# A change to a kernel

A Trainium2 kernel in raw Bass. Each change is traced through the code before it is run; then its result is given, and at the end why.

## The inputs

From the reference program:

~~~python
kernel_name = 'mk_gnn_ffn_d2_gnn_r8_e9f0b8'
~~~

The reference program's inputs, by name, type and shape:

~~~text
x: float32 [6250, 256]
src: int32 [100000]
dst: int32 [100000]
edge_weight: float32 [100000]
L0_gnn_W1: float32 [256, 256]
L0_gnn_al1: float32 [2, 128]
L0_gnn_ar1: float32 [2, 128]
L0_gnn_b1: float32 [2, 128]
L0_gnn_W2: float32 [256, 256]
L0_gnn_al2: float32 [1, 256]
L0_gnn_ar2: float32 [1, 256]
L0_gnn_b2: float32 [1, 256]
L0_ffn_Wg: float32 [256, 8]
L0_ffn_bg: float32 [8]
L0_ffn_W1: float32 [8, 256, 512]
L0_ffn_b1: float32 [8, 512]
L0_ffn_W2: float32 [8, 512, 256]
L0_ffn_b2: float32 [8, 256]
L1_gnn_W1: float32 [256, 256]
L1_gnn_b1: float32 [256]
L1_gnn_W2: float32 [256, 256]
L1_gnn_b2: float32 [256]
L1_gnn_gamma: float32 [256]
L1_gnn_beta: float32 [256]
L1_ffn_Wr: float32 [256, 8]
L1_ffn_br: float32 [8]
L1_ffn_W1: float32 [8, 256, 512]
L1_ffn_b1: float32 [8, 512]
L1_ffn_W2: float32 [8, 512, 256]
L1_ffn_b2: float32 [8, 256]
L1_ffn_gamma: float32 [256]
L1_ffn_beta: float32 [256]
~~~

## The kernel

This version passes the check below. Parts that the changes do not touch are left out, as marked.

~~~python
import concourse.bass as bass
from concourse import mybir
from contextlib import ExitStack
F32 = mybir.dt.float32
BF16 = mybir.dt.bfloat16
I32 = mybir.dt.int32
I16 = mybir.dt.int16
ALU = mybir.AluOpType
ACT = mybir.ActivationFunctionType
AX = mybir.AxisListType
N, D, E = 6250, 256, 100000
HALVES = D // 128
TILE, GROUP_TILES, WIN = 128, 8, 80
GE = TILE * GROUP_TILES
GROUPS = -(-E // GE)
EP = GROUPS * GE
# ... lines 17 to 23 left out
UNROLL = 8
PAIR_TILES = 2 * GROUP_TILES
MAX_STEPS = GROUPS + -(-NP // WIN)
LOOPS = (GROUPS - 2) // UNROLL
LONG_LOOPS = -(-(MAX_STEPS - 2) // UNROLL)
STEP_TAB = 2 * 96
# ... lines 30 to 41 left out
BIG = 1.0e30
EXPERTS, HID = 8, 512
# ... lines 44 to 46 left out
MAX_BLOCKS = (2 * NP + EXPERTS * (BLOCK - 1)) // BLOCK
# ... lines 48 to 51 left out
class Phase:
# ... lines 53 to 62 left out
    def sb(self, name, shape, dt=F32):
        return self.ctx.enter_context(self.nc.sbuf_tensor(f"{self.name}_{name}", shape, dt))
    def ps(self, name, shape, dt=F32):
        return self.ctx.enter_context(self.nc.psum_tensor(f"{self.name}_ps_{name}", shape, dt))
    def sem(self, name):
        self.sems.append(self.nc.alloc_semaphore(f"{self.name}_s_{name}"))
        return self.sems[-1]
# ... lines 70 to 76 left out
def plan_steps(nc, io, keep, dram):
    with Phase(nc, "plan") as ph:
        per = GROUP_TILES
        dst = ph.sb("dst", [GROUPS, per, TILE + 2], I32)
        reset = ph.sb("reset", [GROUPS, per, TILE + 1])
        rr = ph.sb("rr", [GROUPS, 2, 2, per])
        dst16 = ph.sb("dst16", [GROUPS, per, TILE], I16)
        dsti = ph.sb("dsti", [128, TILES], I32)
        first = ph.sb("first", [128, GROUPS], I32)
        last = ph.sb("last", [128, GROUPS], I32)
# ... lines 87 to 89 left out
        ones = ph.sb("ones", [128, GROUPS])
        ends = ph.sb("ends", [128, GROUPS])
# ... lines 92 to 100 left out
        n0 = ph.sb("n0", [128, 2])
# ... lines 102 to 118 left out
        loaded, cols_in, iotas, made, stored, tabs, nils, agg_clear = (
            ph.sem(n) for n in ("loaded", "cols_in", "iotas", "made", "stored", "tabs", "nils", "agg_clear"))
        idsem = ph.sem("idsem")
        block = ph.block()
        half = STEP_TAB // 2
# ... lines 124 to 235 left out
            dve.tensor_copy(keep["n0tab"][:, STEP_TAB:STEP_TAB + 2], niti[:, :])
# ... lines 237 to 248 left out
            dve.tensor_scalar(keep["ew"][:, :], keep["ew"][:, :], 0.0, None, ALU.max)
# ... lines 250 to 285 left out
class SecondRows:
# ... lines 287 to 300 left out
        self.psT, self.psZ = ph.ps("n_t", [128, 512]), ph.ps("n_z", [TILE, 512])
# ... lines 302 to 307 left out
    def start_sp(self, sp):
        sp.dma_start(self.Waug[:, :, 0:D], self.io["W2"].rearrange("(k p) n -> p k n", p=128)).then_inc(self.w_in, 16)
        for c, a in enumerate(("al2", "ar2")):
            sp.dma_start(self.attn[:, c, :], self.io[a].to_broadcast([128, D])).then_inc(self.w_in, 16)
        sp.dma_start(self.bcol[:, :], self.io["b_gat1"]).then_inc(self.w_in, 16)
        for k in range(2):
            sp.sem_inc(self.landed[k], 32)
    def load(self, sp, v, k, row, stored, count):
        if stored is not None:
            sp.wait_ge(stored, count)
            sp.sem_inc(self.tick, 1)
        sp.wait_ge(self.h_ready2, v + 1)
        sp.sem_inc(self.tick, 1)
        sp.dma_start(self.a[k][:, :], self.agg[bass.ds(row, TILE), :]).then_inc(self.agg_in[k], 16)
    def store(self, sp, v, k, row):
        sp.wait_ge(self.er_done, v + 1)
        sp.sem_inc(self.tick, 1)
        sp.dma_start(self.table[bass.ds(row, TILE), :], self.z[k][:, :]).then_inc(self.landed[k], 16)
        sp.dma_start(self.erd[bass.ds(row, TILE), :], self.parts[k][:, :]).then_inc(self.landed[k], 16)
    def finish_sp(self, sp, turns):
        for k in range(2):
            sp.wait_ge(self.landed[k], turns[k] * 32 + 32)
            sp.sem_inc(self.tick, 1)
# ... lines 331 to 342 left out
    def copy_out(self, act, v, k, turn):
# ... lines 344 to 346 left out
        act.activation(self.z[k][:, D + 1:D + 3], self.psZ[:, D:D + 2], ACT.Copy).then_inc(self.z_copied1, 1)
# ... lines 348 to 351 left out
    def turn(self, pe, v, k):
        pe.wait_ge(self.h_ready2, v + 3)
        pe.wait_ge(self.hT_ready1, v + 1)
        for hf in range(HALVES):
            last = pe.transpose(self.psT[:, hf * TILE:(hf + 1) * TILE], self.h[k][:, hf * 128:(hf + 1) * 128], self.ident[:, :])
        last.then_inc(self.turned2, 1)
    def products(self, pe, v, k):
        pe.wait_ge(self.hT_ready1, v + 2)
        pe.wait_ge(self.z_copied1, v + 1)
        for hf in range(HALVES):
            last = pe.matmul(self.psZ[:, 0:D + 2], self.hT[:, hf, :], self.Waug[:, hf, :], start=hf == 0, stop=hf == HALVES - 1)
        last.then_inc(self.z_done1, 1)
# ... lines 364 to 378 left out
    def scale(self, dve, v, k, turn):
# ... lines 380 to 389 left out
    def split(self, dve, v, k):
        dve.wait_ge(self.z_copied1, v + 2)
        er = self.z[k][:, D + 2:D + 3]
# ... lines 393 to 395 left out
        dve.tensor_tensor(self.r1[:, :], er, p[0], ALU.subtract)
        dve.drain()
        dve.tensor_copy(p[1], self.r1[:, :])
        dve.drain()
        dve.tensor_tensor(self.r2[:, :], self.r1[:, :], p[1], ALU.subtract)
        dve.drain()
# ... lines 402 to 421 stand in the diff
        wsb = [ph.sb(f"window{k}", [WIN, AW]) for k in range(2)]
        P = [ph.ps(f"part{k}", [128, 512]) for k in range(2)]
# ... lines 424 to 464 stand in the diff
                                "pool_tick", "act_tick", "pe_tick", "dve_tick"))
# ... lines 466 to 529 stand in the diff
                pool.wait_ge(done8, s + 1)
                pool.wait_ge(idx_ready, s + 1)
                pool.sem_inc(pool_tick, 1)
                for t in range(GROUP_TILES):
                    pool.indirect_dma_start(
                        out=Z[k // 2][:, k % 2 * GROUP_TILES + t, :], out_offset=None, in_=table,
                        in_offset=bass.IndirectOffsetOnAxis(ap=idx[k][:, t:t + 1], axis=0)).then_inc(gathered[k], 16)
# ... lines 537 to 543 left out
        def _(act):
            def copy_idx(s, k):
                g = group(act, s)
                act.activation(idx[k][:, :], keep["src"][:, bass.ds(g * GROUP_TILES, GROUP_TILES)],
                               ACT.Copy).then_inc(idx_ready, 1)
            def local(s, k):
                g = group(act, s)
# ... lines 551 to 558 stand in the diff
                if H == 2:
                    act.activation(Wp[:, 0, :], Dd[:, 0, :], ACT.Exp, scale=-1.0)
                act.activation(W[q][:, :, :], Dd[:, :, :], ACT.Exp, scale=-1.0).then_inc(w_ready, 1)
                act.wait_ge(w_ready, p + 1)
                act.sem_inc(act_tick, 1)
            def scale(s, k, w):
                act.wait_ge(hot0_ready, s + 1)
                act.wait_ge(done8, s + (UNROLL + 1 - HOTS))
# ... lines 567 to 573 stand in the diff
                act.wait_ge(done8, s + (UNROLL + 1))
                if started is not None:
                    act.wait_ge(stored, started)
                act.activation(wsb[k % 2][:, :], P[k % 2][0:WIN, 0:AW], ACT.Copy).then_inc(win_ready2, 1)
                act.wait_ge(win_ready2, s + 3)
                act.dma_start(agg[bass.ds(n0, WIN), 0:AW], wsb[k % 2][:, :]).then_inc(stored, 16)
# ... lines 580 to 585 stand in the diff
            for s in range(UNROLL):
                copy_idx(s, s)
# ... lines 588 to 612 stand in the diff
            if node:
                node.copy_out(act, n * PAIRS, 0, n * (PAIRS // 2))
            window(n * UNROLL + 1, 1, n * (16 * UNROLL) + 32)
            if node:
                left = pairs_left(act)
# ... lines 618 to 620 left out
                with act.Fori(0, left) as i:
                    for k in range(2):
                        node.head(act, i * 2 + (u + 1 + k), k)
                        node.copy_out(act, i * 2 + (u + 1 + k), k, i + (n * (PAIRS // 2) + 1))
            act.wait_ge(stored, n * (16 * UNROLL) + 48)
            act.sem_inc(act_tick, 1)
# ... lines 627 to 634 stand in the diff
            def turn_el(p, b, turn):
                for j in range(2):
                    pe.wait_ge(gathered[2 * b + j], turn * (16 * GROUP_TILES))
                el = Z[b][:, :, :].rearrange("p t (h w) -> p (t h) w", w=HS)[:, :, HW]
                pe.transpose(psT[:, :], el, ident[:, :]) \
                  .then_inc(el_turned, 1)
            def turn_ends(p):
                pe.wait_ge(ends_ready, p + 1)
                pe.sem_inc(row_tick, 1)
                pe.transpose(psR[:, 0:ROWS], Fl[:, TILE - 1:TILE], ident[0:ROWS, 0:ROWS])
                pe.transpose(psR[:, ROWS:2 * ROWS], Bl[:, 0:1], ident[0:ROWS, 0:ROWS]).then_inc(ends_turned, 1)
            def turn_ins(p):
                pe.wait_ge(ins_ready, p + 1)
                pe.sem_inc(row_tick, 1)
                pe.matmul(psK[:, 0:1], ends[:, 0:PT, :].rearrange("o t h -> o (t h)"), ones[:, 0:1], start=True, stop=True)
                pe.matmul(psK[:, 1:2], begins[:, 1:CT1, :].rearrange("o t h -> o (t h)"), ones[:, 0:1],
                          start=True, stop=True).then_inc(ins_turned, 1)
            def columns(p, q):
                pe.wait_ge(max_ready, p + 1)
                for t in range(PT):
                    pe.matmul(psC[:, t * 3 * H:(t + 1) * 3 * H], S0T[:, t * TILE:(t + 1) * TILE],
                              erw[q][:, t // GROUP_TILES, :], start=True, stop=True)
                pe.matmul(psC[:, F0:M0], onesb[:, :], erw[q][0:1, 0, :], start=True, stop=True)
                pe.matmul(psC[:, X0:X0 + H], ones[:, :], ends[:, 0, :], start=True, stop=True)
                pe.matmul(psC[:, X0 + H:X0 + 2 * H], ones[:, :], foremost[:, :], start=True, stop=True)
                pe.transpose(psC[:, M0:X0], M[:, :], ident[0:ROWS, 0:ROWS]).then_inc(cols4, 1)
            def products(s, k, quarter):
                if quarter == 0:
# ... lines 663 to 669 stand in the diff
                    h, t = divmod(u, GROUP_TILES)
                    cols = slice(h * HW, (h + 1) * HW)
                    if t == GROUP_TILES - 1:
                        if h == 0:
                            pe.wait_ge(win_ready2, s + 2)
                        pe.matmul(P[k % 2][0:1, cols], CE[k % HOTS][:, h:h + 1], wsb[1 - k % 2][:, cols],
                                  start=False, stop=False)
                    last = pe.matmul(P[k % 2][0:WIN, cols], S[k % HOTS][:, h, t, :],
                                     Z[k // 2][:, k % 2 * GROUP_TILES + t, h * HS:h * HS + HW],
# ... lines 679 to 742 stand in the diff
            if node:
                node.start_dve(dve)
# ... lines 745 to 747 left out
            def spread(q, s, loaded):
                dve.wait_ge(inputs[q], loaded)
                for j in range(2):
                    dve.tensor_scalar(S0T[:, j * GE:(j + 1) * GE], dstB[q][:, j * GE:(j + 1) * GE],
# ... lines 752 to 758 stand in the diff
            def maxima(p, q):
                dve.wait_ge(el_turned, p + 1)
                dve.tensor_tensor_scan(Fl[:, :], R[q][:, 0:TILE], psT[:, :], -BIG, ALU.add, ALU.max)
                dve.tensor_tensor_scan(Bl[:, TILE - 1::-1], R[q][:, TILE:0:-1], psT[:, TILE - 1::-1], -BIG,
                                       ALU.add, ALU.max)
                dve.tensor_copy(ends[:, 0, :], ends[:, PT, :])
                dve.drain().then_inc(ends_ready, 1)
                dve.wait_ge(ends_turned, p + 1)
                turned = psR[:, :].rearrange("o (c t h) -> o c h t", c=2, h=H)
                reset = rr[q][:, :, :, :, :].rearrange("o c h j t -> o c h (j t)")
# ... lines 769 to 773 left out
                dve.drain().then_inc(ins_ready, 1)
                dve.tensor_tensor(foremost[:, :], ends[:, 0, :], begins[:, 0, :], ALU.max)
                dve.wait_ge(ins_turned, p + 1)
# ... lines 777 to 782 left out
                dve.drain().then_inc(max_ready, 1)
            def logits(p, b):
                dve.wait_ge(cols4, p + (INS + 1))
# ... lines 786 to 790 left out
                dve.tensor_tensor(X[:, 1, :, 0:PT], psC[:, M0:X0].rearrange("p (t h) -> p h t", h=H), er[:, :, 0:PT],
                                  ALU.add)
                dve.tensor_tensor(X[:, :, :, PT], psC[:, X0:X0 + 2 * H].rearrange("p (c h) -> p c h", h=H),
                                  er[:, :, PT].unsqueeze(1).to_broadcast([128, 2, H]), ALU.add)
                dve.drain()
                dve.scalar_tensor_tensor(L[:, :, :, :], X[:, :, :, :], 0.2, X[:, :, :, :], ALU.mult, ALU.max)
# ... lines 797 to 803 stand in the diff
                    for h in range(H):
                        last = dve.tensor_copy(CE[k % HOTS][:, h:h + 1], keep["carry"][0:WIN, bass.ds(s, 1)])
                if H == 2:
                    part = slice(k % 2 * GROUP_TILES, (k % 2 + 1) * GROUP_TILES)
# ... lines 808 to 854 stand in the diff
    for c in range(-deep, 0):
        for f, lag in stages:
            if c + lag >= 0:
                f(c + lag, (c + lag) % 2, (c + lag) // 2)
    with eng.Fori(0, loops) as i:
# ... lines 860 to 893 left out
def attention_rows(nc, io, keep, dram):
    H = 2
    HW = D // H + 1
    HS, AW = HW + 2, D + 2 * H
# ... lines 898 to 900 left out
    with Phase(nc, "rows1") as ph:
# ... lines 902 to 915 left out
        psT = [ph.ps(f"t{k}", [128, 512]) for k in range(HALVES)]
# ... lines 917 to 919 left out
        sems = {n: ph.sem(n) for n in names.split()}
# ... lines 921 to 926 left out
        x_in, store = (sems["x_in0"], sems["x_in1"]), (sems["store0"], sems["store1"])
        block = ph.block()
# ... lines 929 to 931 left out
        def _(sp):
            sp.sem_inc(stored2, 2)
            sp.dma_start(Waug[:, :, 0:D], io["W1"].rearrange("(k p) n -> p k n", p=128)).then_inc(w_in, 16)
            for c, a in enumerate(("al1", "ar1")):
                sp.dma_start(attn[:, c, :], io[a].to_broadcast([128, D])).then_inc(w_in, 16)
            with sp.Fori(0, TURNS) as i:
                for k in range(2):
# ... lines 939 to 941 left out
                    sp.dma_start(chunk_rows(table, c), z[k][:, :, :]).then_inc(store[k], 16)
# ... lines 943 to 989 left out
        def _(pe):
# ... lines 991 to 998 left out
            def products(c, k, used):
# ... lines 1000 to 1008 left out
        def _(dve):
# ... lines 1010 to 1026 left out
            def split(c, k, used):
                dve.wait_ge(z_copied4, c * CT + 2 * CT)
                er = z[k][:, :, :].rearrange("p t (h w) -> p t h w", w=HS)[:, :, :, HS - 1]
# ... lines 1030 to 1041 left out
def after_attention(nc, io, keep, dram):
    ident = keep["ident"]
    with Phase(nc, "post") as ph:
# ... lines 1045 to 1048 left out
        before = ph.sb("before", [NT, EXPERTS, EXPERTS])
# ... lines 1050 to 1055 left out
        sc = ph.sb("scores", [NT, CT, EXPERTS])
# ... lines 1057 to 1060 left out
        psT = [ph.ps(f"t{k}", [128, 512]) for k in range(HALVES)]
# ... lines 1062 to 1066 left out
        x_in, agg_in, store = (x_in0, x_in1), (agg_in0, agg_in1), (store0, store1)
        block = ph.block()
# ... lines 1069 to 1084 left out
        def _(pool):
            pool.sem_inc(x_used2, 2)
            pool.wait_ge(w_in, 64)
            def load(c, k, used):
                pool.wait_ge(x_used2, c + 1)
                pool.sem_inc(ptick, 1)
                pool.dma_start(x[k][:, :, :], chunk_rows(io["x"], c)).then_inc(x_in[k], 16)
                pool.dma_start(agg[k][:, :, :], chunk_rows(dram["agg"], c)[:, :, 0:D + 1]).then_inc(agg_in[k], 16)
# ... lines 1093 to 1164 left out
def dispatch(nc, io, keep, dram):
    TT = CHUNKS * CT
    with Phase(nc, "disp") as ph:
        mask = keep["mask"]
        tri = ph.sb("tri", [NT, NT])
        ones = ph.sb("ones", [NT, NT])
# ... lines 1171 to 1180 left out
        col, coli, row = ph.sb("col", [NT, TT, 2]), ph.sb("coli", [NT, TT, 2], I32), ph.sb("row", [NT, TT, 2])
# ... lines 1182 to 1194 left out
        block = ph.block()
# ... lines 1196 to 1207 left out
        def _(pool):
            pool.iota(lane[:, :], pattern=[[0, 1]], base=0, channel_multiplier=1).then_inc(iot, 1)
            pool.iota(toki[:, :, :], pattern=[[NT, TT], [NP, 2]], base=1, channel_multiplier=1)
            pool.iota(linei[:, :], pattern=[[1, 128]], base=0, channel_multiplier=0)
            pool.drain().then_inc(consts, 1)
            pool.memset(clear[:, :], 0.0).then_inc(cleared, 1)
# ... lines 1214 to 1316 left out
def experts(nc, io, keep, dram):
    ident = keep["ident"]
    BT = BLOCK // 128
    with Phase(nc, "exp") as ph:
# ... lines 1321 to 1328 left out
        psT = ph.ps("t", [128, 512])
# ... lines 1330 to 1336 left out
        ins, store = (in0, in1), (store0, store1)
        rows_in, h_used2 = [ph.sem(f"rows_in{k}") for k in range(2)], ph.sem("h_used2")
        pair = ph.sem("pair")
        block = ph.block()
        LOADS = 4 * 16
        def turns(eng):
            return eng.value_load(keep["blktab"][0:1, MAX_BLOCKS:MAX_BLOCKS + 1], min_val=1, max_val=MAX_BLOCKS // 2)
        def all_but_one(eng):
            return eng.value_load(keep["blktab"][0:1, MAX_BLOCKS + 1:MAX_BLOCKS + 2], min_val=1,
                                  max_val=MAX_BLOCKS // 2 - 1)
        def ahead(eng, front, back):
# ... lines 1348 to 1355 left out
        def _(sp):
            def load_weights(b, k, turn):
                e = sp.value_load(keep["blktab"][0:1, bass.ds(b, 1)], min_val=0, max_val=EXPERTS - 1)
                one = bass.ds(e, 1)
# ... lines 1360 to 1400 left out
        def _(pe):
# ... lines 1402 to 1409 left out
            def products(b, k, turn, next_transposes):
# ... lines 1411 to 1452 left out
def combine(nc, io, keep, dram):
    with Phase(nc, "comb") as ph:
# ... lines 1455 to 1467 left out
        block = ph.block()
# ... lines 1469 to 1501 left out
        def _(act):
            def load(c, k, used):
                act.wait_ge(used2, c + 1)
                act.sem_inc(atick, 1)
                act.dma_start(x1[k][:, :, :], chunk_rows(dram["x1"], c)).then_inc(x1_in[k], 16)
                act.activation(idx[k][:, :].rearrange("p (q t) -> p q t", q=2),
                               keep["slot"][:, :, bass.ds(c * CT, CT)], ACT.Copy).then_inc(idx_ready, 1)
# ... lines 1509 to 1513 left out
        def _(dve):
# ... lines 1515 to 1528 left out
            def scale(c, k, used):
                dve.wait_ge(std_ready, c + 1)
                dve.wait_ge(h2_store[k], used * 16 + 16)
                normalise(dve, h2[k][:, :, 0:D], x2[k], mv[k], rstd)
                dve.drain().then_inc(h2_ready, 1)
            pipeline(dve, (add, 1), (scale, 0))
def mean_walk(nc, io, keep, dram):
    HW, PT = D + 1, PAIR_TILES
    PAIRS, HOTS, LOCAL_AHEAD = UNROLL // 2, 4, 4
    ident, acc, agg, table = keep["ident"], keep["acc"], dram["agg"], dram["h2"]
    with Phase(nc, "walk3") as ph:
# ... lines 1540 to 1542 left out
        weight = [ph.sb(f"weight{k}", [128, GROUP_TILES]) for k in range(UNROLL)]
# ... lines 1544 to 1548 left out
        work = ph.ps("work", [128, 512])
        winx = work[:, 0:WIN]
        gathered = [ph.sem(f"gathered{k}") for k in range(UNROLL)]
# ... lines 1552 to 1560 left out
        ones = ph.sb("n_ones", [1, 128])
# ... lines 1562 to 1572 left out
        psA, psH, psRX, psT = (ph.ps("n_" + n, [128, 512]) for n in ("mean", "hid", "rows", "t"))
        psR, psX = psRX[:, 0:D], psRX[:, D:2 * D]
# ... lines 1575 to 1580 left out
        block = ph.block()
        def row_of(eng, v):
            return eng.value_load(keep["seqtab"][0:1, bass.ds(v, 1)], min_val=0, max_val=NODE_ROWS - TILE)
        def turns(eng):
            return (eng.value_load(keep["n0tab"][0:1, STEP_TAB:STEP_TAB + 1], min_val=LOOPS, max_val=LONG_LOOPS),
                    eng.value_load(keep["n0tab"][0:1, STEP_TAB + 1:STEP_TAB + 2], min_val=LOOPS - 1,
                                   max_val=LONG_LOOPS - 1))
        def pairs_left(eng):
            return eng.value_load(keep["tail"][0:1, 1:2], min_val=LEAST_TAIL // 2, max_val=NODE_TILES // 2)
        def group(eng, s):
            return eng.value_load(keep["gtab"][0:1, bass.ds(s, 1)], min_val=0, max_val=GROUPS - 1)
        def first_node(eng, s):
            return eng.value_load(keep["n0tab"][0:1, bass.ds(s, 1)], min_val=0, max_val=NP)
# ... lines 1594 to 1644 left out
            def pair(base, half, c, turn, on, ahead):
                if c:
                    sp.wait_ge(stored, base * 32 + (32 * c - 16))
                    sp.sem_inc(sp_tick, 1)
                nodes(base, half, c, on)
# ... lines 1650 to 1685 left out
            def scale(s, k):
                act.wait_ge(hot0_ready, s + 1)
                act.wait_ge(done8, s + (UNROLL + 1 - HOTS))
                for t in range(GROUP_TILES):
                    last = act.activation(S[k % HOTS][:, t, :], S0[k % HOTS][:, t, :], ACT.Copy,
                                          scale=weight[k][:, t:t + 1])
                last.then_inc(scaled_ready, 1)
# ... lines 1693 to 1873 left out
            def hot(s, k):
                dve.wait_ge(local_ready, s + 1)
                dve.wait_ge(done8, s + (UNROLL + 1 - HOTS))
                wide = [128, GROUP_TILES, WIN]
                dve.tensor_tensor(S0[k % HOTS][:, :, :], winx.unsqueeze(1).to_broadcast(wide),
                                  dloc[k][:, :].unsqueeze(2).to_broadcast(wide), ALU.is_equal).then_inc(hot0_ready, 1)
                dve.tensor_copy(CE[k % HOTS][:, :], keep["carry"][0:WIN, bass.ds(s, 1)]).then_inc(hot_ready, 1)
# ... lines 1881 to 1947 left out
        before = ph.sb("before", [1, EXPERTS, EXPERTS])
        iot = ph.sb("iota", [1, EXPERTS])
        mean = ph.sb("mean", [128, HALVES])
        sc, ex, rw, load = (ph.sb(n, [1, EXPERTS]) for n in ("sc", "ex", "rw", "load"))
# ... lines 1952 to 1955 left out
        ones = ph.sb("ones", [1, 128])
        ps = ph.ps("lg", [128, 512])
        w_in, mean_ready, logits, e_in, e_out, w2, bc = (ph.sem(n) for n in (
            "w_in", "mean_ready", "logits", "e_in", "e_out", "w2", "bc"))
        block = ph.block()
        @block.sync
        def _(sp):
            for t, a in ((Wr[:, :, :], io["Wr"].rearrange("(k p) n -> p k n", p=128)), (br[:, :], io["br"]),
                         (before[:, :, :], io["before"][0:1]), (iot[:, :], io["iota8"])):
                sp.dma_start(t, a).then_inc(w_in, 16)
            sp.wait_ge(w_in, 64)
# ... lines 1967 to 1976 left out
        def _(act):
            for n in range(3):
                act.wait_ge(e_in, n + 1)
                w = EXPERTS if n < 2 else 2
                act.activation((ex if n < 2 else tw)[:, 0:w], (sc if n < 2 else tw)[:, 0:w], ACT.Exp).then_inc(e_out, 1)
# ... lines 1982 to 2040 left out
def batch_ffn(nc, io, keep, dram, out):
# ... lines 2042 to 2046 left out
    with Phase(nc, "ffn") as ph:
# ... lines 2048 to 2066 left out
        rows_in, store = (rows_in0, rows_in1), (store0, store1)
        block = ph.block()
        UNITS = K * HC
        loads = 16 * (2 + 4 * K)
        PAIRS = WHOLE // 2
# ... lines 2072 to 2205 left out
    dram = {
        "n0": scratch("step_n0", [1, STEP_TAB], I32), "g": scratch("step_group", [1, STEP_TAB], I32),
        "n0f": scratch("step_n0f", [1, STEP_TAB]), "reset1": scratch("seg_reset", [TILES, TILE + 1]), "reset2": scratch("seg_reset_twice", [2 * TILES, TILE + 1]), "rr": scratch("tile_reset", [GROUPS, 4 * GROUP_TILES]),
        "dst16": scratch("dst16", [GROUPS, GE], I16),
        "z2": scratch("z_two_heads", [NP, AGG_W + 4]), "er2": scratch("er_two_heads", [NA, 6], BF16),
        "z1": scratch("z_one_head", [NODE_ROWS, D + 3]), "er1": scratch("er_one_head", [NODE_ROWS, 3], BF16),
# ... lines 2212 to 2218 left out
        keep = {
            "ident": kp.sb("ident", [128, 128]), "src": kp.sb("src", [128, TILES], I32),
            "ew": kp.sb("ew", [128, TILES]), "dst": kp.sb("dst", [128, TILES]),
            "winx": kp.sb("winx", [128, WIN]), "n0tab": kp.sb("n0tab", [1, STEP_TAB + 2], I32),
            "gtab": kp.sb("gtab", [1, STEP_TAB], I32), "minus_n0B": kp.sb("minus_n0B", [128, STEP_TAB]),
            "nodeB": kp.sb("nodeB", [128, STEP_TAB]), "carry": kp.sb("carry", [128, STEP_TAB]),
# ... lines 2225 to 2252 left out
    src, dst, ew = v["src"], v["dst"], v["edge_weight"]
    src = np.concatenate([src, np.zeros(EP - E, src.dtype)])
    ew = np.concatenate([ew, np.zeros(EP - E, ew.dtype)])
    dst = np.concatenate([dst, np.full(EP - E + 1, PAD_DST, dst.dtype)])
    around = np.concatenate([np.full(1, -1, dst.dtype), dst])
    before = np.tril(np.ones((EXPERTS, EXPERTS), np.float32), -1)
# ... lines 2259 to 2293 left out
~~~

## The check

Each version is built for the chip and then run in the instruction-level simulator with its race detector on. The run must end, and the outputs must be finite and agree with the reference within bounds. A version can fail by a data race, a semaphore race, a deadlock, NaN or inf, wrong values, a read of memory that it has not written, or a refusal by the build. The simulator fills memory that was never written with NaN and refuses most reads of bytes that still belong to an earlier tile.

## Change 1, to the kernel above

~~~diff
--- before.py
+++ after.py
@@ -402,20 +402,19 @@
         dve.tensor_copy(p[2], self.r2[:, :])
         dve.drain().then_inc(self.er_done, 1)
 def edge_walk(nc, keep, dram, name, table, heads, nodes=None):
-    H, gat = max(heads, 1), heads > 0
+    H = heads
     HW = D // H + 1
-    HS = HW + 2 if gat else HW
+    HS = HW + 2
     RW, AW = H * HS, H * HW
     ROWS, PT, CT1 = H * PAIR_TILES, PAIR_TILES, PAIR_TILES + 1
     ident = keep["ident"]
-    er_rows = None if not gat else dram["er2"] if H == 2 else dram["er1"]
+    er_rows = dram["er2"] if H == 2 else dram["er1"]
     agg = dram["agg"]
     with Phase(nc, name) as ph:
         Z = [ph.sb(f"rows{k}", [128, PT, RW]) for k in range(UNROLL // 2)]
         idx = [ph.sb(f"idx{k}", [128, GROUP_TILES], I32) for k in range(UNROLL)]
-        LOCAL_AHEAD = 4
+        LOCAL_AHEAD = 6
         dloc = [ph.sb(f"dloc{k}", [128, GROUP_TILES]) for k in range(UNROLL)]
-        weight = None if gat else [ph.sb(f"weight{k}", [128, GROUP_TILES]) for k in range(UNROLL)]
         HOTS = 4
         S = [ph.sb(f"whot{k}", [128, H, GROUP_TILES, WIN]) for k in range(HOTS)]
         CE = [ph.sb(f"carry{k}", [WIN, H]) for k in range(HOTS)]
@@ -424,41 +423,40 @@
         S0 = [ph.sb(f"hot{k}", [128, GROUP_TILES, WIN]) for k in range(HOTS)]
         work = ph.ps("work", [128, 512])
         winx = work[:, 0:WIN]
-        if gat:
-            INS = UNROLL // 2
-            dstB = [ph.sb(f"dstB{k}", [WIN, PT * TILE], I16) for k in range(INS)]
-            erw = [ph.sb(f"erw{k}", [WIN, 2, 3 * H], BF16) for k in range(INS)]
-            R = [ph.sb(f"reset{k}", [ROWS, TILE + 1]) for k in range(INS)]
-            rr = [ph.sb(f"rr{k}", [1, 2, H, 2, GROUP_TILES]) for k in range(INS)]
-            S0T = ph.sb("hotT", [WIN, PT * TILE], BF16)
-            Fl = ph.sb("fmax", [ROWS, TILE])
-            Bl = ph.sb("bmax", [ROWS, TILE])
-            M = ph.sb("smax", [ROWS, TILE])
-            ends = ph.sb("ends", [1, CT1, H])
-            begins = ph.sb("begins", [1, CT1, H])
-            foremost = ph.sb("foremost", [1, H])
-            gkc = ph.sb("gkc", [ROWS, 2])
-            Dd = ph.sb("d", [128, H, CT1])
-            W = [ph.sb(f"w{k}", [128, H, CT1]) for k in range(2)]
-            ones = ph.sb("ones", [1, 128])
-            onesb = ph.sb("onesb", [1, 128], BF16)
-            rows_bank = ph.ps("row_scores", [128, 512])
-            psT = rows_bank[0:ROWS, 0:TILE]
-            psR = rows_bank[0:1, TILE:TILE + 2 * ROWS]
-            psK = rows_bank[0:ROWS, TILE + 2 * ROWS:TILE + 2 * ROWS + 2]
-            F0, M0 = PT * 3 * H, CT1 * 3 * H
-            X0 = M0 + ROWS
-            psC = ph.ps("cols", [128, 512])
-            Cf = work[0:ROWS, WIN:WIN + TILE]
-            Wp = work[:, WIN + TILE:WIN + TILE + H * CT1].rearrange("p (h t) -> p h t", h=H)
-            er = ph.sb("er", [128, H, CT1])
-            X, L = ph.sb("x", [128, 2, H, CT1]), ph.sb("l", [128, 2, H, CT1])
-            LOADS = 16 * (2 + 2 + 2 + 2)
-            inputs = [ph.sem(f"inputs{k}") for k in range(INS)]
-            (cols4, el_turned, ends_ready, ends_turned, ins_ready, ins_turned, max_ready, x_ready, w_ready,
-             sp_tick, row_tick) = (ph.sem(n) for n in (
-                 "cols4", "el_turned", "ends_ready", "ends_turned", "ins_ready", "ins_turned", "max_ready",
-                 "x_ready", "w_ready", "sp_tick", "row_tick"))
+        INS = UNROLL // 2
+        dstB = [ph.sb(f"dstB{k}", [WIN, PT * TILE], I16) for k in range(INS)]
+        erw = [ph.sb(f"erw{k}", [WIN, 2, 3 * H], BF16) for k in range(INS)]
+        R = [ph.sb(f"reset{k}", [ROWS, TILE + 1]) for k in range(INS)]
+        rr = [ph.sb(f"rr{k}", [1, 2, H, 2, GROUP_TILES]) for k in range(INS)]
+        S0T = ph.sb("hotT", [WIN, PT * TILE], BF16)
+        Fl = ph.sb("fmax", [ROWS, TILE])
+        Bl = ph.sb("bmax", [ROWS, TILE])
+        M = ph.sb("smax", [ROWS, TILE])
+        ends = ph.sb("ends", [1, CT1, H])
+        begins = ph.sb("begins", [1, CT1, H])
+        foremost = ph.sb("foremost", [1, H])
+        gkc = ph.sb("gkc", [ROWS, 2])
+        Dd = ph.sb("d", [128, H, CT1])
+        W = [ph.sb(f"w{k}", [128, H, CT1]) for k in range(2)]
+        ones = ph.sb("ones", [1, 128])
+        onesb = ph.sb("onesb", [1, 128], BF16)
+        rows_bank = ph.ps("row_scores", [128, 512])
+        psT = rows_bank[0:ROWS, 0:TILE]
+        psR = rows_bank[0:1, TILE:TILE + 2 * ROWS]
+        psK = rows_bank[0:ROWS, TILE + 2 * ROWS:TILE + 2 * ROWS + 2]
+        F0, M0 = PT * 3 * H, CT1 * 3 * H
+        X0 = M0 + ROWS
+        psC = ph.ps("cols", [128, 512])
+        Cf = work[0:ROWS, WIN:WIN + TILE]
+        Wp = work[:, WIN + TILE:WIN + TILE + H * CT1].rearrange("p (h t) -> p h t", h=H)
+        er = ph.sb("er", [128, H, CT1])
+        X, L = ph.sb("x", [128, 2, H, CT1]), ph.sb("l", [128, 2, H, CT1])
+        LOADS = 16 * (2 + 2 + 2 + 2)
+        inputs = [ph.sem(f"inputs{k}") for k in range(INS)]
+        (cols4, el_turned, ends_ready, ends_turned, ins_ready, ins_turned, max_ready, x_ready, w_ready,
+         sp_tick, row_tick) = (ph.sem(n) for n in (
+             "cols4", "el_turned", "ends_ready", "ends_turned", "ins_ready", "ins_turned", "max_ready",
+             "x_ready", "w_ready", "sp_tick", "row_tick"))
         gathered = [ph.sem(f"gathered{k}") for k in range(UNROLL)]
         (idx_ready, local_ready, hot0_ready, hot_ready, scaled_ready, done8, win_ready2, stored, consts, pool_tick, act_tick, pe_tick, dve_tick) = (
             ph.sem(n) for n in ("idx_ready", "local_ready", "hot0_ready", "hot_ready", "scaled_ready", "done8", "win_ready2", "stored", "consts",
@@ -466,64 +464,65 @@
         node = nodes(ph) if nodes else None
         block = ph.block()
         PAIRS = UNROLL // 2
-        AHEAD = 2
+        AHEAD = 3
         def row_of(eng, v):
             return eng.value_load(keep["seqtab"][0:1, bass.ds(v, 1)], min_val=0, max_val=NODE_ROWS - TILE)
         def pairs_left(eng):
             return eng.value_load(keep["tail"][0:1, 1:2], min_val=LEAST_TAIL // 2, max_val=NODE_TILES // 2)
         def turns(eng):
             return eng.value_load(keep["n0tab"][0:1, STEP_TAB:STEP_TAB + 1], min_val=LOOPS, max_val=LONG_LOOPS)
+        def rest_of(eng):
+            return eng.value_load(keep["n0tab"][0:1, STEP_TAB + 1:STEP_TAB + 2], min_val=LOOPS - 1, max_val=LONG_LOOPS - 1)
         def group(eng, s):
             return eng.value_load(keep["gtab"][0:1, bass.ds(s, 1)], min_val=0, max_val=GROUPS - 1)
         def first_node(eng, s):
             return eng.value_load(keep["n0tab"][0:1, bass.ds(s, 1)], min_val=0, max_val=NP)
-        if gat:
-            @block.sync
-            def _(sp):
-                def load(p, q):
-                    sp.wait_ge(cols4, p + 1)
-                    sp.sem_inc(sp_tick, 1)
-                    for j in range(2):
-                        g, n0 = group(sp, p * 2 + j), first_node(sp, p * 2 + j)
-                        one = bass.ds(g, 1)
-                        sp.dma_start(dstB[q][:, j * GE:(j + 1) * GE], dram["dst16"][one, :].to_broadcast([WIN, GE])) \
-                          .then_inc(inputs[q], 16)
-                        sp.dma_start(erw[q][:, j, :], er_rows[bass.ds(n0, WIN), :]).then_inc(inputs[q], 16)
-                        sp.dma_start(R[q][j * GROUP_TILES * H:(j + 1) * GROUP_TILES * H, :],
-                                     dram[f"reset{H}"][bass.ds(g * (GROUP_TILES * H), GROUP_TILES * H), :]) \
-                          .then_inc(inputs[q], 16)
-                        sp.dma_start(rr[q][:, :, :, j, :],
-                                     dram["rr"][one, :].rearrange("o (c h t) -> o c h t", c=2, h=2)[:, :, 0:H, :]) \
-                          .then_inc(inputs[q], 16)
-                n = turns(sp)
-                for p in range(AHEAD + 1):
-                    load(p, p)
-                if node:
-                    node.start_sp(sp)
-                    node.load(sp, 0, 0, row_of(sp, 0), None, None)
-                with sp.Fori(0, n) as i:
-                    for m in range(1, PAIRS + 1):
-                        p = i * PAIRS + m
-                        if node:
-                            node.load(sp, p, m % 2, row_of(sp, p), stored, i * (32 * PAIRS) + (32 * m - 16))
-                        load(p + AHEAD, (m + AHEAD) % INS)
-                        if node:
-                            node.store(sp, p - 1, (m - 1) % 2, row_of(sp, p - 1))
-                if node:
-                    node.store(sp, n * PAIRS, 0, row_of(sp, n * PAIRS))
-                    left = pairs_left(sp)
-                    u = n * PAIRS + 1
-                    node.load(sp, u, 1, row_of(sp, u), stored, n * (16 * UNROLL) + 48)
-                    with sp.Fori(0, left) as i:
-                        node.load(sp, i * 2 + (u + 1), 0, row_of(sp, i * 2 + (u + 1)), None, None)
-                        node.store(sp, i * 2 + u, 1, row_of(sp, i * 2 + u))
-                        node.load(sp, i * 2 + (u + 2), 1, row_of(sp, i * 2 + (u + 2)), None, None)
-                        node.store(sp, i * 2 + (u + 1), 0, row_of(sp, i * 2 + (u + 1)))
-                    node.store(sp, left * 2 + u, 1, row_of(sp, left * 2 + u))
-                    node.finish_sp(sp, [left + (n * (PAIRS // 2) + 1)] * 2)
-                for p in range(AHEAD):
-                    sp.wait_ge(inputs[(1 + p) % INS], n * LOADS + LOADS)
+        @block.sync
+        def _(sp):
+            def load(p, q):
+                sp.wait_ge(cols4, p + 1)
                 sp.sem_inc(sp_tick, 1)
+                for j in range(2):
+                    g, n0 = group(sp, p * 2 + j), first_node(sp, p * 2 + j)
+                    one = bass.ds(g, 1)
+                    sp.dma_start(dstB[q][:, j * GE:(j + 1) * GE], dram["dst16"][one, :].to_broadcast([WIN, GE])) \
+                      .then_inc(inputs[q], 16)
+                    sp.dma_start(erw[q][:, j, :], er_rows[bass.ds(n0, WIN), :]).then_inc(inputs[q], 16)
+                    sp.dma_start(R[q][j * GROUP_TILES * H:(j + 1) * GROUP_TILES * H, :],
+                                 dram[f"reset{H}"][bass.ds(g * (GROUP_TILES * H), GROUP_TILES * H), :]) \
+                      .then_inc(inputs[q], 16)
+                    sp.dma_start(rr[q][:, :, :, j, :],
+                                 dram["rr"][one, :].rearrange("o (c h t) -> o c h t", c=2, h=2)[:, :, 0:H, :]) \
+                      .then_inc(inputs[q], 16)
+            n = turns(sp)
+            for p in range(AHEAD + 1):
+                load(p, p % INS)
+            if node:
+                node.start_sp(sp)
+                node.load(sp, 0, 0, row_of(sp, 0), None, None)
+            with sp.Fori(0, n) as i:
+                for m in range(1, PAIRS + 1):
+                    p = i * PAIRS + m
+                    if node:
+                        node.load(sp, p, m % 2, row_of(sp, p), stored, i * (32 * PAIRS) + (32 * m - 16))
+                    load(p + AHEAD, (m + AHEAD) % INS)
+                    if node:
+                        node.store(sp, p - 1, (m - 1) % 2, row_of(sp, p - 1))
+            if node:
+                node.store(sp, n * PAIRS, 0, row_of(sp, n * PAIRS))
+                left = pairs_left(sp)
+                u = n * PAIRS + 1
+                node.load(sp, u, 1, row_of(sp, u), stored, n * (16 * UNROLL) + 48)
+                with sp.Fori(0, left) as i:
+                    node.load(sp, i * 2 + (u + 1), 0, row_of(sp, i * 2 + (u + 1)), None, None)
+                    node.store(sp, i * 2 + u, 1, row_of(sp, i * 2 + u))
+                    node.load(sp, i * 2 + (u + 2), 1, row_of(sp, i * 2 + (u + 2)), None, None)
+                    node.store(sp, i * 2 + (u + 1), 0, row_of(sp, i * 2 + (u + 1)))
+                node.store(sp, left * 2 + u, 1, row_of(sp, left * 2 + u))
+                node.finish_sp(sp, [left + (n * (PAIRS // 2) + 1)] * 2)
+            for p in range(AHEAD):
+                sp.wait_ge(inputs[(1 + p) % INS], n * LOADS + LOADS)
+            sp.sem_inc(sp_tick, 1)
         @block.gpsimd
         def _(pool):
             def gather(s, k):
@@ -551,8 +550,6 @@
                 cols = bass.ds(g * GROUP_TILES, GROUP_TILES)
                 last = act.activation(dloc[k][:, :], keep["dst"][:, cols], ACT.Identity,
                                       bias=keep["minus_n0B"][:, bass.ds(s, 1)])
-                if not gat:
-                    last = act.activation(weight[k][:, :], keep["ew"][:, cols], ACT.Copy)
                 last.then_inc(local_ready, 1)
             def exps(p, q):
                 act.wait_ge(x_ready, p + 1)
@@ -567,7 +564,7 @@
                 for t in range(GROUP_TILES):
                     col = k % 2 * GROUP_TILES + t
                     last = act.activation(S[k % HOTS][:, H - 1, t, :], S0[k % HOTS][:, t, :], ACT.Copy,
-                                          scale=w[:, H - 1, col:col + 1] if gat else weight[k][:, t:t + 1])
+                                          scale=w[:, H - 1, col:col + 1])
                 last.then_inc(scaled_ready, 1)
             def window(s, k, started):
                 n0 = first_node(act, s)
@@ -580,6 +577,7 @@
                 copy_idx(s + UNROLL, k)
                 local(s + LOCAL_AHEAD, (k + LOCAL_AHEAD) % UNROLL)
             act.sem_inc(win_ready2, 2)
+            act.sem_inc(scaled_ready, HOTS)
             act.wait_ge(consts, 1)
             if node:
                 node.start_act(act)
@@ -588,25 +586,23 @@
             for s in range(LOCAL_AHEAD):
                 local(s, s)
             n = turns(act)
-            if gat:
-                exps(0, 0)
-            scale(0, 0, W[0] if gat else None)
-            scale(1, 1, W[0] if gat else None)
+            exps(0, 0)
+            scale(0, 0, W[0])
+            scale(1, 1, W[0])
             act.dma_start(agg[NODE_ROWS:NODE_ROWS + WIN, 0:AW], wsb[1][:, :]).then_inc(stored, 16)
             with act.Fori(0, n) as i:
                 for m in range(PAIRS):
                     p = i * PAIRS + m
+                    w = W[(m + 1) % 2]
+                    exps(i * PAIRS + (m + 1), (m + 1) % 2)
+                    scale(i * UNROLL + (2 * m + 2), (2 * m + 2) % UNROLL, w)
+                    scale(i * UNROLL + (2 * m + 3), (2 * m + 3) % UNROLL, w)
                     if node:
                         node.head(act, p, m % 2)
                     window(i * UNROLL + 2 * m, 2 * m, i * (16 * UNROLL) + (16 * 2 * m + 16))
                     if node:
                         node.copy_out(act, p, m % 2, i * (PAIRS // 2) + m // 2)
-                    if gat:
-                        exps(i * PAIRS + (m + 1), (m + 1) % 2)
-                    w = W[(m + 1) % 2] if gat else None
-                    scale(i * UNROLL + (2 * m + 2), (2 * m + 2) % UNROLL, w)
                     window(i * UNROLL + (2 * m + 1), 2 * m + 1, i * (16 * UNROLL) + (16 * (2 * m + 1) + 16))
-                    scale(i * UNROLL + (2 * m + 3), (2 * m + 3) % UNROLL, w)
             if node:
                 node.head(act, n * PAIRS, 0)
             window(n * UNROLL, 0, n * (16 * UNROLL) + 16)
@@ -627,8 +623,7 @@
         @block.tensor
         def _(pe):
             pe.sem_inc(done8, UNROLL)
-            if gat:
-                pe.sem_inc(cols4, INS)
+            pe.sem_inc(cols4, INS)
             pe.wait_ge(consts, 1)
             if node:
                 node.start_pe(pe)
@@ -663,7 +658,7 @@
                     pe.wait_ge(hot_ready, s + 1)
                     pe.wait_ge(win_ready2, s + 1)
                 if quarter * H // 4 == H - 1 and quarter * H % 4 == 0:
-                    pe.wait_ge(scaled_ready, s + 1)
+                    pe.wait_ge(scaled_ready, s + (HOTS + 1))
                     pe.sem_inc(pe_tick, 1)
                 part = GROUP_TILES * H // 4
                 for u in range(quarter * part, (quarter + 1) * part):
@@ -679,64 +674,55 @@
                                      start=t == 0, stop=t == GROUP_TILES - 1)
                     if u == GROUP_TILES * H - 1:
                         last.then_inc(done8, 1)
-            n = turns(pe)
-            def pair(p, m, s, turn, ahead):
-                b = (m + 1) % PAIRS
+            n, rest = turns(pe), rest_of(pe)
+            def pair(p, m, s, turn):
+                b = (m + 2) % PAIRS
                 products(s, 2 * m, 0)
+                if turn is not None:
+                    turn_el(p + 2, b, turn)
                 products(s, 2 * m, 1)
                 if node:
                     node.turn(pe, p, m % 2)
                 products(s, 2 * m, 2)
-                if ahead:
-                    turn_el(p + 1, b, turn)
+                if turn is not None:
+                    turn_ends(p + 2)
                 products(s, 2 * m, 3)
                 if node:
                     node.products(pe, p, m % 2)
-                if ahead:
-                    turn_ends(p + 1)
                 products(s + 1, 2 * m + 1, 0)
-                if ahead:
-                    turn_ins(p + 1)
-                products(s + 1, 2 * m + 1, 1)
-                if ahead:
-                    columns(p + 1, (m + 1) % INS)
-                products(s + 1, 2 * m + 1, 2)
-                products(s + 1, 2 * m + 1, 3)
-            if gat:
-                turn_el(0, 0, 1)
-                turn_ends(0)
-                turn_ins(0)
-                columns(0, 0)
-                with pe.Fori(0, n) as i:
-                    for m in range(PAIRS):
-                        pair(i * PAIRS + m, m, i * UNROLL + 2 * m, i + (1 + (m + 1) // PAIRS), True)
-                pair(n * PAIRS, 0, n * UNROLL, None, False)
-                if node:
-                    left = pairs_left(pe)
-                    u = n * PAIRS + 1
-                    node.turn(pe, u, 1)
-                    node.products(pe, u, 1)
-                    with pe.Fori(0, left) as i:
-                        for k in range(2):
-                            node.turn(pe, i * 2 + (u + 1 + k), k)
-                            node.products(pe, i * 2 + (u + 1 + k), k)
-            else:
-                with pe.Fori(0, n) as i:
-                    for j in range(UNROLL):
-                        pe.wait_ge(gathered[j], i * (16 * GROUP_TILES) + 16 * GROUP_TILES)
-                        for quarter in range(4):
-                            products(i * UNROLL + j, j, quarter)
-                for j in range(2):
-                    pe.wait_ge(gathered[j], n * (16 * GROUP_TILES) + 16 * GROUP_TILES)
-                    for quarter in range(4):
-                        products(n * UNROLL + j, j, quarter)
+                if turn is not None:
+                    turn_ins(p + 2)
+                for quarter in range(1, 4):
+                    products(s + 1, 2 * m + 1, quarter)
+                if turn is not None:
+                    columns(p + 2, b)
+            for p in range(2):
+                turn_el(p, p, 1)
+                turn_ends(p)
+                turn_ins(p)
+                columns(p, p)
+            with pe.Fori(0, rest) as i:
+                for m in range(PAIRS):
+                    pair(i * PAIRS + m, m, i * UNROLL + 2 * m, i + (1 + (m + 2) // PAIRS))
+            for m in range(PAIRS):
+                more = m + 2 <= PAIRS
+                pair(rest * PAIRS + m, m, rest * UNROLL + 2 * m, rest + (1 + (m + 2) // PAIRS) if more else None)
+            pair(n * PAIRS, 0, n * UNROLL, None)
+            if node:
+                left = pairs_left(pe)
+                u = n * PAIRS + 1
+                node.turn(pe, u, 1)
+                node.products(pe, u, 1)
+                with pe.Fori(0, left) as i:
+                    for k in range(2):
+                        node.turn(pe, i * 2 + (u + 1 + k), k)
+                        node.products(pe, i * 2 + (u + 1 + k), k)
         @block.vector
         def _(dve):
-            if gat:
-                dve.memset(onesb[:, :], 1.0)
-                dve.memset(ones[:, :], 1.0)
-                dve.memset(ends[:, :, :], -BIG)
-                dve.memset(begins[:, :, :], -BIG)
+            dve.memset(onesb[:, :], 1.0)
+            dve.memset(ones[:, :], 1.0)
+            dve.memset(ends[:, :, :], -BIG)
+            dve.memset(begins[:, :, :], -BIG)
             for k in range(2):
                 dve.memset(wsb[k][:, :], 0.0)
             dve.tensor_copy(winx, keep["winx"][:, :])
@@ -752,7 +738,7 @@
                                       keep["nodeB"][0:WIN, bass.ds(s + j, 1)], None, ALU.is_equal)
             def hot(s, k):
                 dve.wait_ge(local_ready, s + 1)
-                dve.wait_ge(done8, s + (UNROLL + 1 - HOTS))
+                dve.wait_ge(scaled_ready, s + 1)
                 wide = [128, GROUP_TILES, WIN]
                 dve.tensor_tensor(S0[k % HOTS][:, :, :], winx.unsqueeze(1).to_broadcast(wide),
                                   dloc[k][:, :].unsqueeze(2).to_broadcast(wide), ALU.is_equal).then_inc(hot0_ready, 1)
@@ -797,7 +783,8 @@
                 dve.drain()
                 dve.tensor_tensor(Dd[:, :, :], L[:, 1, :, :], L[:, 0, :, :], ALU.subtract).then_inc(x_ready, 1)
             def hots(s, k, w):
-                if gat and k % 2 == 0:
+                dve.wait_ge(done8, s + (UNROLL + 1 - HOTS))
+                if k % 2 == 0:
                     last = dve.tensor_scalar(CE[k % HOTS][:, :], w[0:WIN, :, PT], keep["carry"][0:WIN, bass.ds(s, 1)], None,
                                              ALU.mult)
                 else:
@@ -808,47 +795,51 @@
                     last = dve.tensor_tensor(S[k % HOTS][:, 0, :, :], S0[k % HOTS][:, :, :],
                                              Wp[:, 0, part].unsqueeze(2).to_broadcast([128, GROUP_TILES, WIN]), ALU.mult)
                 last.then_inc(hot_ready, 1)
-            def pair(p, m, s, loaded, half):
-                q = m % 2
+            def scores(p, m, s, loaded):
                 spread(m % INS, s, loaded)
                 hot(s, 2 * m % UNROLL)
                 hot(s + 1, (2 * m + 1) % UNROLL)
                 maxima(p, m % INS)
-                if node and m:
-                    node.split(dve, p - 1, 1 - q)
+            def weights(p, m, s):
                 logits(p, m % PAIRS)
                 dve.wait_ge(w_ready, p + 1)
                 dve.sem_inc(dve_tick, 1)
-                hots(s, 2 * m % UNROLL, W[q])
-                hots(s + 1, (2 * m + 1) % UNROLL, W[q])
+                hots(s, 2 * m % UNROLL, W[m % 2])
+                hots(s + 1, (2 * m + 1) % UNROLL, W[m % 2])
+            def pair(p, m, s, half, turn, first):
+                weights(p + 1, m + 1, s + 2)
+                if node and not first:
+                    node.split(dve, p - 1, (m - 1) % 2)
+                if turn is not None:
+                    scores(p + 2, m + 2, s + 4, turn)
                 if node:
-                    node.scale(dve, p, q, half)
-            n = turns(dve)
-            if gat:
-                pair(0, 0, 0, LOADS, 0)
-                with dve.Fori(0, n) as i:
-                    for m in range(1, PAIRS + 1):
-                        pair(i * PAIRS + m, m, i * UNROLL + 2 * m, i * LOADS + LOADS * (m // INS + 1),
-                             i * (PAIRS // 2) + m // 2)
-                if node:
-                    node.split(dve, n * PAIRS, 0)
-                    left = pairs_left(dve)
-                    u, half = n * PAIRS + 1, n * (PAIRS // 2)
-                    node.scale(dve, u, 1, half)
-                    with dve.Fori(0, left) as i:
-                        node.scale(dve, i * 2 + (u + 1), 0, i + (half + 1))
-                        node.split(dve, i * 2 + u, 1)
-                        node.scale(dve, i * 2 + (u + 2), 1, i + (half + 1))
-                        node.split(dve, i * 2 + (u + 1), 0)
-                    node.split(dve, left * 2 + u, 1)
-            else:
-                with dve.Fori(0, n) as i:
-                    for j in range(UNROLL):
-                        hot(i * UNROLL + j, j)
-                        hots(i * UNROLL + j, j, None)
-                for j in range(2):
-                    hot(n * UNROLL + j, j)
-                    hots(n * UNROLL + j, j, None)
+                    node.scale(dve, p, m % 2, half)
+            n, rest = turns(dve), rest_of(dve)
+            scores(0, 0, 0, LOADS)
+            weights(0, 0, 0)
+            scores(1, 1, 2, LOADS)
+            for m in range(PAIRS):
+                pair(m, m, 2 * m, m // 2, LOADS * (1 + (m + 2) // INS), m == 0)
+            with dve.Fori(0, rest - 1) as i:
+                for m in range(PAIRS):
+                    pair(i * PAIRS + (PAIRS + m), m, i * UNROLL + (UNROLL + 2 * m), i * (PAIRS // 2) + (PAIRS // 2 + m // 2),
+                         i * LOADS + LOADS * (2 + (m + 2) // INS), False)
+            for m in range(PAIRS):
+                pair(rest * PAIRS + m, m, rest * UNROLL + 2 * m, rest * (PAIRS // 2) + m // 2,
+                     rest * LOADS + LOADS * (1 + (m + 2) // INS) if m + 2 <= PAIRS else None, False)
+            if node:
+                node.split(dve, n * PAIRS - 1, 1)
+                node.scale(dve, n * PAIRS, 0, n * (PAIRS // 2))
+                node.split(dve, n * PAIRS, 0)
+                left = pairs_left(dve)
+                u, half = n * PAIRS + 1, n * (PAIRS // 2)
+                node.scale(dve, u, 1, half)
+                with dve.Fori(0, left) as i:
+                    node.scale(dve, i * 2 + (u + 1), 0, i + (half + 1))
+                    node.split(dve, i * 2 + u, 1)
+                    node.scale(dve, i * 2 + (u + 2), 1, i + (half + 1))
+                    node.split(dve, i * 2 + (u + 1), 0)
+                node.split(dve, left * 2 + u, 1)
 def pipeline(eng, *stages):
     deep = max(lag for f, lag in stages)
     loops = (CHUNKS - deep) // 2
~~~

### Trace

1. Hunks in order.
 - The header drops the `gat` alternatives, sets `LOCAL_AHEAD` from 4 to 6, and drops `weight`. Buffers and banks keep their shapes (`work`, `rows_bank`, `cols`, P0, P1).
 - `AHEAD` goes from 2 to 3, and `rest_of` reads `n0tab[STEP_TAB+1]`. The sync body is dedented.
 - ACT: `scaled_ready` starts at `HOTS`. `exps` and both `scale` calls move ahead of `head` and `window`.
 - PE: `scaled_ready` wait becomes `s + (HOTS + 1)`. `turn_el`, `turn_ends`, `turn_ins` and `columns` now serve pair p+2, and two pairs are prepared in the prologue.
 - DVE: `hot` waits on `scaled_ready`, and `hots` takes the `done8` wait. `pair` becomes weights(p+1), split(p-1), scores(p+2), scale(p), with the first and last loop trips peeled.

2. Do the input slots survive `AHEAD = 3` with `INS = 4`? Prologue loads 0..3 wait `cols4` at 1..4, and PE's `pe.sem_inc(cols4, INS)` gives 4. Load 4 (i=0, m=1) waits for 5, which is columns(0). That follows maxima(0), hence the reads of `dstB[0]`, `R[0]` and `rr[0]`; the reads of `erw[0]` are in columns(0) itself. The last load is 4n+3, so each slot holds (n+1)·128. The closing waits on slots 1, 2, 3 at `n * LOADS + LOADS` match.

3. Are the table indices in range? GROUPS = 98. `min_val=LOOPS` is 12; NP stands in an omitted line, so the longest walk cannot be summed exactly. Loads now reach step 8n+7, below the 8n+9 that `copy_idx(s + UNROLL, k)` already reaches in `gtab`. `n0tab[STEP_TAB+1]` is covered by `keep["n0tab"][:, STEP_TAB:STEP_TAB + 2]` in the plan.

4. Is `dloc` overwritten early by `local(s + 6)`? It lands in slot (s+6)%8, last used by hot(s-2). `act.wait_ge(done8, s + (UNROLL + 1))` in `window` means products(s) finished, and those needed hot_ready after hot(s). Closed.

5. S0, S and CE have four slots. hot(s) waits `scaled_ready, s + 1`; with 4 initially that is scale(s-4), the ACT reader of the S0 slot. The DVE reader hots(s-4) is earlier on the same queue, with the drains of `maxima` between. S and CE writes in `hots` wait `done8, s + 5`, which with 8 initially is products(s-4). ACT's `scale` keeps the same `done8` wait. PE's `s + 5` on `scaled_ready` is scale(s). The counts agree.

6. Shared banks. `psC`: columns(p+2) waits `max_ready, p + 3`, signalled after weights(p+1), so logits(p+1) has read psC. `S0T`: spread(p+2) follows logits(p+1), which waited for columns(p+1). `work`: ACT writes Wp between `x_ready` and `w_ready`, while DVE sits at `dve.wait_ge(w_ready, p + 1)`, so `winx` and `Cf` are not touched then. The Trainium skill forbids two engines in one PSUM bank and quadrant at once; this handshake keeps them apart.

7. Loop counts. DVE runs 4 + 4(rest-1) + 4 = 4(rest+1) pairs; with rest = n-1 that is 4n. The last peeled trip gives scores up to 4n (m=2) and weights up to 4n (m=3). PE gives 4·rest + 4 + 1 pairs, and its final `turn=None` falls at m=3 and on the tail. These agree.

8. Does the new interleaving make progress without `node`? In pair 0, DVE weights(1) needs columns(1) from PE's prologue, which needs scores(1). That is done. ACT exps(1) starts the loop after exps(0), scale(0), scale(1). DVE scores(2) needs hot(4) and hot(5): local_ready 6 comes from the six prologue locals, and scaled_ready 6 from scale(1). el_turned 3 comes from PE pair 0 after products(0, 0, 0). Without `node`, PE then reaches `turn_ends(2)` freely, so this order advances.

9. Now with `node`. PE pair p issues, in order, products(s) quarter 0, `turn_el(p + 2, b, turn)`, quarter 1, `node.turn(pe, p, m % 2)`, quarter 2, `turn_ends(p + 2)`. The node call begins with `pe.wait_ge(self.h_ready2, v + 3)`. What raises it?
 The body of `scale` and the initial increment are in omitted lines. The printed uses fix the meaning: `load` waits `h_ready2, v + 1` before refilling `a[k]` of two slots, so the count starts at 2 and v+3 means row tile v of `h[k]` is made. That same wait guards the transpose of `self.h[k]`.
 Which engine makes h? `a[k]` lands under `agg_in[k]`, a per-slot semaphore that needs a turn number. Of the calls before the transpose, only `scale(self, dve, v, k, turn)` carries one. So h(v) derives from DVE's `scale(v)`.

10. DVE pair 0 by hand: weights(1, 1, 2), no split since `first`, scores(2, 2, 4, LOADS), then `node.scale(dve, 0, 0, 0)`. Inside scores(2), `maxima(2, 2)` signals ends_ready to 3 and stops at `dve.wait_ge(ends_turned, p + 1)`, value 3. PE's prologue gave `ends_turned` 2. The third increment is turn_ends(2) in PE pair 0.
 PE pair 0 stands at node.turn(0), waiting `h_ready2` at 3. That needs scale(0), which sits behind maxima(2) on DVE's queue. PE's turn_ends(2) sits behind node.turn(0) on PE's queue.
 So DVE waits for PE and PE waits for DVE. The skill gives VectorE a strict FIFO queue and keeps matmuls in program order, so neither can pass its wait.

11. Could the old order explain an innocent reading? There DVE pair p ended in scale(p) and only pair p+1 ran maxima(p+1), while PE put turn(p) before turn_el(p+1) and turn_ends(p+1). Scale(p) therefore preceded the maxima that needed the later PE work. The change moves scores(p+2) ahead of scale(p) on DVE but leaves turn(p) ahead of turn_ends(p+2) on PE. No split, load or store on SP breaks the cycle: SP's load(0) of `a[0]` needs only h_ready2 at 1.

12. Weighing. Slots, counts and PSUM banks close, so no race stands before the cycle. The cycle is met in the first pair of a walk given `nodes`, on every schedule. The doubt left is the omitted body of `scale` and the initial value of `h_ready2`, both pinned by the printed waits. The forecast is a hang.

Verdict before the run: it deadlocks (chance of passing: 7 in 100).

### Result

The version deadlocked.

~~~text
DeadlockException: Deadlock detected!
simulate(): machine quiescent with 9 timeline(s) still parked — deadlock:
  Core 0: DVE waits for PE, PE waits for DVE.
  The program has branches, so an instruction said to be still to come may never run.
  Core 0: DVE is stuck at I-4660 (TensorScalarPtr, kernel.py:756): walk1_s_ends_turned (Sem107) is 2 and must be >= 3. PE I-3668 (Matmult, kernel.py:640) would add 1, but comes 11 instructions after I-3653, where PE is stuck; 6 more instructions would add to it.
  Core 0: PE is stuck at I-3653 (RegisterAlu, just before kernel.py:356): walk1_s_n_h_ready2 (Sem142) is 2 and must be >= 3. DVE I-4681 (Drain, just before kernel.py:772) would add 1, but comes 18 instructions after I-4660, where DVE is stuck; 15 more instructions would add to it.
  Core 0: SP is stuck at I-1330 (EventSemaphore, just before kernel.py:325): walk1_s_n_er_done (Sem147) is 0 and must be >= 1. DVE I-4711 (Drain, just before kernel.py:737) would add 1, but comes 43 instructions after I-4660, where DVE is stuck; 15 more instructions would add to it.
  Core 0: ACT is stuck at I-2628 (RegisterAlu, just before kernel.py:340): walk1_s_n_turned2 (Sem143) is 2 and must be >= 3. PE I-3656 (Matmult, kernel.py:356) would add 1, but comes 2 instruction
~~~

## Trying a fix

Steps 9 and 10 found this fault. DVE I-4660 is `maxima(2, 2)` needing `ends_turned` 3; PE I-3653 is `node.turn(0)` needing `h_ready2` 3. The repair must put `scale(p)` before `scores(p + 2)` on DVE; moving PE's turn would also delay ACT's `head` and `window`.

~~~diff
--- before.py
+++ after.py
@@ -811,8 +811,8 @@
                 if node and not first:
                     node.split(dve, p - 1, (m - 1) % 2)
+                if node:
+                    node.scale(dve, p, m % 2, half)
                 if turn is not None:
                     scores(p + 2, m + 2, s + 4, turn)
-                if node:
-                    node.scale(dve, p, m % 2, half)
             n, rest = turns(dve), rest_of(dve)
             scores(0, 0, 0, LOADS)
~~~

With the patch, `scale(p)` no longer sits behind `turn_ends(p + 2)`. Its load needs windows only through 2p-3 and `scale(p - 2)`, all from earlier pairs. PE's turn can then pass and reach `turn_ends(p + 2)`. No count or buffer changes, and the tail already runs `split` directly before `scale`. The remaining risks are left-out waits in `scale` and a race in the later pairs, which the first run never reached. Chance of passing: 85 in 100.

The patched version passed the check.

The pass confirms that the new order of `split`, `scale` and `scores` ends with right values; the patched version was not run on a chip. The patch cures the fault, since `scale(p)` no longer waits behind PE work queued after `node.turn`. On DVE's queue `scores(p + 2)` now comes behind `scale(p)`. The try's word "must" was too strong: on PE, moving `node.turn` behind `turn_ins` is another place to mend, not run here. `node.products` would have to move behind `node.turn` with it, since it waits for the `hT` made from that transpose.

## Why change 1 failed

The rule is that no engine may wait for an increment that another engine has queued behind a wait for something the first engine does only later in its own queue. Before the change `scale(p)` stood ahead of `maxima(p + 1)` on DVE's queue.

The rule follows from the code's waits. The Trainium skill, in "Debugging Trainium Hangs", lists unsatisfiable semaphore waits as a cause, so a chip would hang too (not run).

The trace in hindsight. The forecast of a hang was right, and step 10 decided it.

Steps 9 and 10 rested on left-out lines: the body of `scale`, inferred from the turn number that it is given, and the initial value of `h_ready2`, inferred from `load`'s `v + 1` and `turn`'s `v + 3`. The first result bears out what the cycle needs of both. Step 3's unseen NP stays open in the trace. Steps 2 to 7 judged slots, indices, banks and loop counts that the first run, stopping in the first pair, tested only in small part; step 6 took up `psC` and `work`, and not the banks `rows_bank`, P0 and P1; the patched version passes in the simulator with those lines kept.

To carry over. When software pipelining moves a stage a pair earlier on one engine, list the waits of each engine for one pair in queue order, and check that no increment a wait needs is queued behind a wait that itself needs, directly or through further engines, something queued after the first wait, including calls into helper code such as `node.turn` and `node.scale`.
